# A change to a kernel

A Trainium2 kernel in raw Bass. Each change is traced through the code before it is run; then its result is given, and at the end why.

## The inputs

The reference program's inputs, by name, type and shape:

~~~text
x: float32 [6250, 128]
src: int32 [200000]
dst: int32 [200000]
edge_type_200: int32 [200000]
L0_gnn_emb_rel: float32 [200, 128]
L0_gnn_loop_weight: float32 [128, 128]
L0_gnn_attn_fc_w: float32 [128, 384]
L0_gnn_attn_fc2_w: float32 [1, 128]
L1_gnn_rel_embed: float32 [200, 128]
L1_gnn_W_r1: float32 [128, 128]
L1_gnn_W_sl1: float32 [128, 128]
L1_gnn_W_el1: float32 [128, 128]
L1_gnn_W_r2: float32 [128, 128]
L1_gnn_W_sl2: float32 [128, 128]
L1_gnn_W_el2: float32 [128, 128]
~~~

## The kernel

This version passes the check below. Parts that the changes do not touch are left out, as marked.

~~~python
from contextlib import ExitStack, contextmanager
import concourse.bass as bass
from concourse import mybir
F32 = mybir.dt.float32
BF16 = mybir.dt.bfloat16
I32 = mybir.dt.int32
ALU = mybir.AluOpType
ACT = mybir.ActivationFunctionType
AX = mybir.AxisListType.X
P = 128
N, D, R, E = 6250, 128, 200, 200000
TN = 125
NT = N // TN
PAIRS = NT // 2
C = 34
HC = C // 2
WIN = C * P
SAMP = 32
EP = 125
EW = E // EP
NS = EW // SAMP
NBMAX = -(-E // WIN)
PADW = -(-(NBMAX * WIN + WIN) // P)
PAD = P * PADW
NODST = 16383.0
HW = 132
GRP = 4
NG = -(-C // GRP)
L0_LINKS = 35
G = 5
KG = N // G
GB = 128
NGB = -(-KG // GB)
KGP = NGB * GB
GC = 2
GRAN = SAMP
GW = GC * P // GRAN
ROWP = 32
BG = 50
BD = BG * G
NB = KG // BG
HI = NT
CW = G * HI
RG = 5
NAB = 5
LEAD = 2
SLOPE = (1.0 / 8.0 + 1.0 / 3.0) / 2.0
EPS = 1e-5
assert NB * BG == KG and KG * G == N and BD == 2 * TN and (BG // 2) % NAB == 0 and 2 * CW <= 512 and CW <= 256
assert EP * EW == E and NS * SAMP == EW and NT * TN == N and PAIRS * 2 == NT
class Chain:
    def __init__(self, eng, sem, passed):
        self.passed = passed
        self.eng, self.sem, self.base, self.count = eng, sem, 0, 0
    def link(self, ins):
        ins.then_inc(self.sem, 1)
        self.count += 1
        self.eng.wait_ge(self.sem, self.base + self.count)
    def link_alone(self, ins):
        self.link(ins)
        self.eng.nop().then_inc(self.passed, 1)
    @contextmanager
    def turns(self, turn, each, turns):
        outer = self.base + self.count
        self.base, self.count = outer + turn * each, 0
        yield
        assert self.count == each, (self.count, each)
        self.base, self.count = outer + turns * each, 0
def build(nc, x, src, dst, etype, emb_rel, loop_w, fc_w, fc2_w, rel_emb, W_r, W_sl, W_el, out):
    ctx = ExitStack()
    with ctx:
        def sb(name, shape, dt=F32):
            return ctx.enter_context(nc.sbuf_tensor(name, shape, dt))
        def sem(name):
            return ctx.enter_context(nc.semaphore(name))
        def dram(name, shape, dt):
            return nc.dram_tensor(name, shape, dt, kind="Internal").ap()
        srcp, dstp, etp = (dram(n, (E + PAD,), I32) for n in ("src_padded", "dst_padded", "etype_padded"))
        rec = dram("edge_records", (E // GRAN + ROWP, 2 * GRAN), F32)
        starts = dram("group_starts", (KGP + NGB,), F32)
        table = [dram("rows0", (N, HW), F32), dram("rows1", (N, D), F32), dram("rows2", (N, D), F32)]
        arena = sb("arena", [P, 27680])
        arena_at = [0]
        def carve(shape, dt=F32):
            n = 1
            for d_ in shape[1:]:
                n *= d_
            n = n if dt in (F32, I32) else n // 2
            v_ = arena[:, arena_at[0]:arena_at[0] + n]
            arena_at[0] += n
            assert arena_at[0] <= 27680
            if dt != F32:
                v_ = v_.bitcast(dt)
            names = "abcd"[:len(shape) - 1]
            if len(names) > 1:
                v_ = v_.rearrange("p (%s) -> p %s" % (" ".join(names), " ".join(names)), **dict(zip(names[1:], shape[2:])))
            return v_
        res = sb("res", [P, NT, D])
        ys = sb("ys", [P, NT, D])
# ... lines 100 to 107 left out
        niso = sb("niso", [P, NT])
        rows = carve([P, 2, C, HW])
        srcw = sb("srcw", [P, 2, C], I32)
        dstw = sb("dstw", [P, 2, C], I32)
# ... lines 112 to 119 left out
        wexp = sb("wexp", [P, C + 1])
        hot = carve([P, C, P])
        hotb = carve([P, C, P], BF16)
        hotT = carve([P, C, P], BF16)
        toh = carve([P, C, R], BF16)
        xs = carve([P, NT, HW])
        arena_at[0] = 0
        AT = carve([P, 2, HI, BD], BF16)
        hs = carve([P, 3, NT, D], BF16)
        ohm = carve([P, RG, GC, CW], BF16)
        ohl = carve([P, RG, GC, P], BF16)
        idx = carve([P, 2 * GC, KGP], BF16)
        idxf = carve([P, 2, 2 * GC, BG])
        x1r = carve([P, 2, 2, D])
        arena_at[0] = 0
        recw = carve([P, NGB, GW, 2 * GRAN])
        recc = carve([P, 2, 2, GW * GRAN])
        rem = carve([P, 5, D])
        gmax = sb("gmax", [P, NG])
        bmax = sb("bmax", [P, 1])
        mrun = sb("mrun", [P, 2])
        mold = sb("mold", [P, 4])
        bm = sb("bm", [P, 2])
        bmr = sb("bmr", [P, 2, 2])
        bm3 = sb("bm3", [P, 3, 2], BF16)
        look = sb("look", [P, C, 2])
        acc = sb("acc", [P, 2, HW])
        cacc = sb("cacc", [P, 2, R])
        sT = sb("sT", [P, BD])
        gst_i = sb("gst_i", [P, 2, NGB], I32)
        gstf = sb("gstf", [P, 2, NGB])
        gidx = sb("gidx", [P, GW, NGB], I32)
        kcol = sb("kcol", [P, NGB])
# ... lines 153 to 194 left out
        bank = [ctx.enter_context(nc.psum_tensor(f"bank{i}", [P, 512], F32)) for i in range(8)]
        S = {}
        def s(name):
            if name not in S:
                S[name] = sem(name)
            return S[name]
        for name in ("recs_ready rec_stored padr_ready ld_src deg_ready pre_ps rp_ready rpT rpT_ready gst_stored st_pad "
                     "gst_loaded gi_ready wT_ready wT_ps idx_done ok_ps ok_ready tri_ready ld_w loads_x ld_dst ld_next "
                     "out_stored pads edges iotas consts nb_ready v3_ready vrb_ready vsd emb_t rrow_ps part_ready cnt_ps "
                     "lowT low_ps low_in dve_seq dve_passed pool_passed act_passed pool_c x_ready xt_ready mx_done mt_done "
                     "bm_ready lk_ready d_ready w_ready oh_ready mask_ready wm_ready acc_ready c_ready cc_ready ct_ready "
                     "ctc_ready er_ready er_done st_out sp_passed ").split():
            s(name)
        win = [sem(f"win{p}") for p in range(2)]
        win_free = [sem(f"win_free{p}") for p in range(2)]
        gath = [[sem(f"gath{p}{j}") for j in range(2)] for p in range(2)]
        wgat = [sem(f"wgat{b}") for b in range(NGB)]
        dense = [{n: sem(f"{n}_d{k}") for n in ("oh", "built", "ev", "dn", "st", "ou", "split", "x1_free", "seq")}
                 | {"x1": [sem(f"x1_d{k}{q}") for q in range(2)]} for k in range(2)]
        lay = [{"hot_ready": dense[k]["oh"], "acc_ready": dense[k]["dn"], "s_ready": dense[k]["st"], "sT_ready": dense[k]["built"],
                "sTc_ready": dense[k]["ev"], "o_ready": dense[k]["ou"],
                "win": [sem(f"win_{k}{p}") for p in range(2)],
                "win_free": [sem(f"win_free_{k}{p}") for p in range(2)],
                "gath": [[sem(f"gath_{k}{p}{j}") for j in range(2)] for p in range(2)]} for k in range(2)]
        ph = [{n: sem(f"{n}_ph{k}") for n in ("nsrc", "staged", "tp", "xt", "mp", "nd", "stored")
               + (("var", "rs") if k < 2 else ())} for k in range(3)]
        block = ctx.enter_context(nc.Block())
        def windows(eng, nb):
            @contextmanager
            def loop():
                with eng.Fori(0, PAIRS) as i:
                    with eng.Fori(0, nb) as b:
                        yield i, b, i * nb + b
            return loop()
        def at(t, q, i):
            return t[:, bass.ds(2 * i + q, 1), :].rearrange("p a f -> p (a f)")
        def window_list(a, start):
            return a[bass.ds(start, WIN)].rearrange("(p c) -> p c", c=C)
        @block.sync
        def _(sp):
            sp.dma_start(dall[0:EP, 0:EW], dst.rearrange("(p e) -> p e", p=EP)).then_inc(s("ld_dst"), 16)
# ... lines 236 to 255 left out
            nb = sp.value_load(plan_i[0:1, NT:NT + 1], min_val=1, max_val=NBMAX)
            def load_windows(win, free, x1=False):
                with windows(sp, nb) as (i, b, n):
                    for p in range(2):
                        first = sp.value_load(plan_i[0:1, bass.ds(2 * i + p, 1)], min_val=0, max_val=E)
                        sp.wait_ge(free[p], n + 1)
                        for a, w in ((srcp, srcw), (dstp, dstw), (etp, etw)):
                            sp.dma_start(w[:, p, :], window_list(a, first + b * WIN)).then_inc(win[p], 16)
                        if x1:
                            sp.dma_start(x1r[0:TN, p, 0, :], table[1][bass.ds((2 * i + p) * TN, TN)]).then_inc(win[p], 16)
            load_windows(win, win_free)
            sp.wait_ge(s("st_pad"), 1)
            sp.dma_start(starts[KG:KGP + NGB].rearrange("(a n) -> a n", a=1), part[0:1, 0:KGP + NGB - KG]).then_inc(s("gst_stored"), 16)
            sp.wait_ge(s("rpT_ready"), 1)
            sp.dma_start(starts[0:KG].rearrange("(t g) -> t g", g=TN // G), sT[0:NT, 0:TN // G]).then_inc(s("gst_stored"), 16)
            sp.wait_ge(s("gst_stored"), 32)
            for j in range(2):
                sp.dma_start(gstf[:, j, :], starts[j:j + KGP].rearrange("(b p) -> p b", p=GB),
                             allow_slow_non_contiguous=True).then_inc(s("gst_loaded"), 16)
            sp.wait_ge(s("ok_ready"), 1)
            ok = sp.value_load(ok_i[0:1, 0:1], min_val=0, max_val=1)
            for k in range(2):
                sp.wait_ge(ph[k + 1]["nsrc"], NT)
                sp.dma_start(table[k + 1].rearrange("(t p) f -> p t f", p=TN), ys[0:TN, :, :]).then_inc(ph[k + 1]["stored"], 16)
                if k == 1:
                    sp.wait_ge(ph[1]["stored"], 16)
                    with sp.If(ok):
                        def load_x1(B, q, n):
                            sp.wait_ge(dense[1]["x1_free"], n + 1)
                            sp.dma_start(x1r[0:TN, q, :, :], table[1][bass.ds(B * BD, BD)].rearrange("(h p) f -> p h f", p=TN))\
                                .then_inc(dense[1]["x1"][q], 16)
                        with sp.Fori(0, NB // 2) as i:
                            for q in range(2):
                                load_x1(2 * i + q, q, 2 * i + q)
                        load_x1(NB - 1, 0, NB - 1)
                    with sp.Else():
                        load_windows(lay[k]["win"], lay[k]["win_free"], True)
                else:
                    with sp.If(ok):
                        sp.nop().then_inc(s("sp_passed"), 1)
                    with sp.Else():
                        load_windows(lay[k]["win"], lay[k]["win_free"])
            sp.wait_ge(s("st_out"), 1)
            sp.dma_start(out.rearrange("(t p) f -> p t f", p=TN), ys[0:TN, :, :]).then_inc(s("out_stored"), 16)
            sp.wait_ge(s("out_stored"), 16)
        @block.gpsimd
        def _(pool):
            pool.memset(padz[:, 0:PADW], 0).then_inc(s("pads"), 1)
            pool.memset(padz[:, PADW:2 * PADW], int(NODST)).then_inc(s("pads"), 1)
            pool.iota(iota_i[:], [[1, 256]], base=0, channel_multiplier=0).then_inc(s("iotas"), 1)
            pool.iota(thr_i[:], [[TN, NT + 1]], base=0, channel_multiplier=0).then_inc(s("iotas"), 1)
            pool.iota(kcol_i[:], [[CW * GB, NGB]], base=0, channel_multiplier=CW).then_inc(s("iotas"), 1)
            pool.iota(jw_i[:], [[WIN, NBMAX]], base=0, channel_multiplier=0).then_inc(s("iotas"), 1)
            pool.memset(ident[:], 0.0).then_inc(s("pool_c"), 1)
            pool.wait_ge(s("pool_c"), 1)
# ... lines 311 to 317 left out
            for p in range(2):
                pool.nop().then_inc(win_free[p], 1)
                for k in range(2):
                    pool.nop().then_inc(lay[k]["win_free"][p], 1)
            for k in range(3):
                pool.nop().then_inc(ph[k]["tp"], 2)
            def stage_rows(k, source):
                with pool.Fori(0, PAIRS) as i:
                    for q in range(2):
                        if k > 0:
                            pool.wait_ge(ph[k]["nsrc"], 2 * i + q + 1)
                        pool.wait_ge(ph[k]["tp"], 2 * i + q + 1)
                        pool.tensor_copy(stage[:, q, :], source[:, bass.ds(2 * i + q, 1), 0:D].rearrange("p a f -> p (a f)"))\
                            .then_inc(ph[k]["staged"], 1)
            pool.wait_ge(s("loads_x"), 16)
# ... lines 333 to 335 left out
            def gather(tab, width, stored, win, gath, n0, lists=48):
                pool.wait_ge(stored, 16)
                with windows(pool, nb) as (i, b, n):
                    for p in range(2):
                        pool.wait_ge(win[p], (n + 1) * lists)
                        pool.nop().then_inc(s("pool_passed"), 1)
                        for c in range(C):
                            pool.indirect_dma_start(
                                out=rows[:, p, c, 0:width], out_offset=None, in_=tab,
                                in_offset=bass.IndirectOffsetOnAxis(ap=srcw[:, p, c:c + 1], axis=0)
                            ).then_inc(gath[p][c // HC], 16)
# ... lines 347 to 349 left out
            for b in range(NGB):
                for j in range(GW):
                    pool.indirect_dma_start(
                        out=recw[:, b, j, :], out_offset=None, in_=rec,
                        in_offset=bass.IndirectOffsetOnAxis(ap=gidx[:, j, b:b + 1], axis=0)).then_inc(wgat[b], 16)
            pool.wait_ge(s("ok_ready"), 1)
            ok = pool.value_load(ok_i[0:1, 0:1], min_val=0, max_val=1)
            for k in range(2):
                with pool.If(ok):
                    pool.nop().then_inc(s("pool_passed"), 1)
                with pool.Else():
                    gather(table[k + 1], D, ph[k + 1]["stored"], lay[k]["win"], lay[k]["gath"], k + 1, 48 + 16 * k)
        @block.scalar
        def _(act):
# ... lines 364 to 373 left out
            def node_phase(k):
                with act.Fori(0, PAIRS) as i:
                    if k > 0:
                        for q in range(2):
                            act.wait_ge(ph[k]["nsrc"], 2 * i + q + 1)
                            act.wait_ge(ph[k]["tp"], 2 * i + q + 1)
                            act.activation(stage[:, q, :], at(ys, q, i), ACT.Copy).then_inc(ph[k]["staged"], 1)
                    for q in range(2):
                        act.wait_ge(ph[k]["tp"], 2 * i + q + 3)
                        act.activation(nT[:, q, :], bank[q][:, 0:P], ACT.Copy).then_inc(ph[k]["xt"], 1)
            node_phase(0)
            with windows(act, nb) as (i, b, n):
                for p in range(2):
                    t = 2 * n + p
# ... lines 388 to 398 left out
                    act.wait_ge(s("er_ready"), t + 1)
                    act.activation(erT[:, bass.ds((2 * i + p) * TN, TN)], bank[6][:, 0:TN], ACT.Copy).then_inc(s("er_done"), 1)
            act.wait_ge(ph[1]["var"], 2)
            act.activation(rstd[:], mv[:, :, 1], ACT.Sqrt, bias=epst[:, 0:1]).then_inc(ph[1]["rs"], 1)
            act.activation(norm[:], degs[:], ACT.Sqrt).then_inc(ph[1]["rs"], 1)
            node_phase(1)
            for b in range(NGB):
                act.wait_ge(s("wT_ps"), b + 1)
                act.activation(idx[:, :, b * GB:(b + 1) * GB], bank[4 + b % 2][:, :].rearrange("p (m g) -> p m g", g=GB), ACT.Copy)\
                    .then_inc(s("idx_done"), 1)
            act.wait_ge(s("ok_ready"), 1)
            ok = act.value_load(ok_i[0:1, 0:1], min_val=0, max_val=1)
            for k in range(2):
                if k == 1:
                    node_phase(2)
                with act.If(ok):
                    X = dense[k]
                    def block(B, q):
                        act.wait_ge(X["dn"], B + 1)
                        for m in range(BG // 2):
                            act.wait_ge(X["built"], B * BG + 2 * m + 2 + RG)
                            act.activation(AT[:, q, :, 2 * m * G:2 * m * G + 2 * G],
                                           bank[m % NAB][:, 0:2 * CW].rearrange("p (d h) -> p h d", h=HI), ACT.Copy).then_inc(X["ev"], 1)
                    with act.Fori(0, NB // 2) as i:
                        for q in range(2):
                            block(2 * i + q, q)
                    block(NB - 1, 0)
                with act.Else():
                    act.nop().then_inc(s("act_passed"), 1)
            act.wait_ge(ph[0]["var"], 1)
            act.activation(rstd[:], mv[:, :, 1], ACT.Sqrt, bias=epst[:, 0:1]).then_inc(ph[0]["rs"], 1)
        @block.tensor
        def _(pe):
            pe.wait_ge(s("consts"), 2)
            pe.wait_ge(s("part_ready"), 1)
            pe.matmul(bank[7][0:1, 0:NT + 2], ones[0:EP, 0:1], part[0:EP, :], start=True, stop=True).then_inc(s("cnt_ps"), 1)
            pe.wait_ge(s("ld_w"), 16 * 14)
            for j in range(3):
                m = pe.matmul(bank[4][:, j:j + 1], wfc[:, j * D:(j + 1) * D], w2[:, 0:1], start=True, stop=True)
            m.then_inc(s("v3_ready"), 1)
            pe.transpose(bank[5][:, 0:P], embr[:, 0, :], ident[:])
            pe.transpose(bank[5][:, P:R], embr[0:R - P, 1, :], ident[0:R - P, 0:R - P]).then_inc(s("emb_t"), 1)
            pe.wait_ge(s("vrb_ready"), 1)
            pe.matmul(bank[6][:, 0:R], vrb[:], embT[:], start=True, stop=True).then_inc(s("rrow_ps"), 1)
            def node_phase(k, rhs, width):
                with pe.Fori(0, PAIRS) as i:
                    for q in range(2):
                        pe.wait_ge(ph[k]["staged"], 2 * i + q + 1)
                        pe.transpose(bank[q][:, 0:P], stage[:, q, :], ident[:]).then_inc(ph[k]["tp"], 1)
                    for q in range(2):
                        pe.wait_ge(ph[k]["xt"], 2 * i + q + 1)
                        pe.wait_ge(ph[k]["nd"], 2 * i + q + 1)
                        pe.matmul(bank[2 + q][:, 0:width], nT[:, q, :], rhs, start=True, stop=True).then_inc(ph[k]["mp"], 1)
            pe.wait_ge(s("vsd"), 1)
            pe.wait_ge(s("loads_x"), 16)
# ... lines 454 to 456 left out
            pe.wait_ge(s("low_in"), 1)
            pe.matmul(bank[4][:, 256:257], ones[0:1, :], lows[0:1, 2:3], start=True, stop=True).then_inc(s("low_ps"), 1)
            pe.wait_ge(s("nb_ready"), 1)
            nb = pe.value_load(plan_i[0:1, NT:NT + 1], min_val=1, max_val=NBMAX)
            with windows(pe, nb) as (i, b, n):
                for p in range(2):
                    t = 2 * n + p
# ... lines 464 to 489 left out
                    pe.wait_ge(s("ctc_ready"), 2 * t + 2)
                    pe.matmul(bank[6][:, 0:P], relr[:, 0, :], cT[:, 0, :], start=True, stop=False)
                    pe.matmul(bank[6][:, 0:P], relr[0:R - P, 1, :], cT[0:R - P, 1, :], start=False, stop=True).then_inc(s("er_ready"), 1)
            pe.wait_ge(s("deg_ready"), 1)
            pe.matmul(bank[7][:, 0:NT], tri[0:TN, :], degt[0:TN, :], start=True, stop=True)
            pe.matmul(bank[7][:, 64:64 + NT], ones[0:TN, :], degt[0:TN, :], start=True, stop=True).then_inc(s("pre_ps"), 1)
            pe.wait_ge(s("rp_ready"), 1)
            pe.wait_ge(s("er_done"), nb * NT)
            pe.transpose(bank[6][:, 0:P], tmp[:, 0, :], ident[:]).then_inc(s("rpT"), 1)
            pe.wait_ge(s("ok_ps"), 1)
            pe.matmul(bank[6][0:1, 256:257], ones[:, 0:1], fin[:, 0:1], start=True, stop=True).then_inc(s("ok_ps"), 1)
            node_phase(1, wself[:, 0, :], 2 * D)
            for b in range(NGB):
# ... lines 503 to 511 left out
            for k in range(2):
                if k == 1:
                    node_phase(2, wself[:, 1, :], 2 * D)
                with pe.If(ok):
                    X = dense[k]
                    pe.wait_ge(ph[k + 1]["mp"], NT)
                    pe.wait_ge(ph[k + 1]["nd"], NT + 2)
                    def build(B, g):
                        m, half = g // 2, g % 2
                        pe.wait_ge(X["oh"], B * BG + g + 1)
                        if half == 0:
                            pe.wait_ge(X["ev"], B * (BG // 2) + m + 1)
                        for c in range(GC):
                            r = pe.matmul(bank[m % NAB][:, half * CW:(half + 1) * CW], ohl[:, g % RG, c, :], ohm[:, g % RG, c, :],
                                          start=(c == 0), stop=(c == GC - 1))
                        r.then_inc(X["built"], 1)
                    def product(B, q, h):
                        if h == 0:
                            pe.wait_ge(X["ev"], (B + 1) * (BG // 2) + NAB)
                        for j in range(3):
                            r = pe.matmul(bank[5 + q][:, 0:BD], hs[0:TN, j, h, :], AT[0:TN, q, h, :],
                                          start=(h == 0 and j == 0), stop=(h == HI - 1 and j == 2))
                        if h == HI - 1:
                            r.then_inc(X["dn"], 1)
                    def project(B):
                        pe.wait_ge(X["st"], B + 1)
                        for hh in range(2):
                            r = pe.matmul(bank[7][0:TN, hh * D:(hh + 1) * D], sT[:, hh * TN:(hh + 1) * TN], wr[:, k, :],
                                          start=True, stop=True)
                        r.then_inc(X["ou"], 1)
                    def block(B, q, before):
                        for g in range(BG + LEAD):
                            if g < BG:
                                build(B, g)
                            if g == 12 and before >= 2:
                                project(B - 2)
                            if g >= LEAD and before >= 1:
                                product(B - 1, 1 - q, g - LEAD)
                    block(0, 0, 0)
                    pe.wait_ge(X["split"], 1)
                    block(1, 1, 1)
                    with pe.Fori(1, NB // 2) as i:
                        for q in range(2):
                            block(2 * i + q, q, 2)
                    block(NB - 1, 0, 2)
                    for h in range(HI):
                        product(NB - 1, 0, h)
                    project(NB - 2)
                    project(NB - 1)
                with pe.Else():
                    L = lay[k]
                    with windows(pe, nb) as (i, b, n):
                        for p in range(2):
                            t = 2 * n + p
                            for c in range(C):
                                if c % HC == 0:
                                    pe.wait_ge(L["gath"][p][c // HC], (n + 1) * (16 * HC))
                                pe.wait_ge(L["hot_ready"], t * C + c + 1)
                                m = pe.matmul(bank[3 + p][:, 0:D], hot[:, c, :], rows[:, p, c, 0:D], start=(c == 0), stop=(c == C - 1))
                            m.then_inc(L["acc_ready"], 1)
                            pe.wait_ge(L["s_ready"], t + 1)
                            pe.transpose(bank[5][:, 0:P], agg[:], ident[:]).then_inc(L["sT_ready"], 1)
                            pe.wait_ge(L["sTc_ready"], t + 1)
                            pe.matmul(bank[6][0:TN, 0:D], sT[:, 0:TN], wr[:, k, :], start=True, stop=True).then_inc(L["o_ready"], 1)
        @block.vector
        def _(v):
            ch = Chain(v, s("dve_seq"), s("dve_passed"))
# ... lines 579 to 652 left out
            for k in range(3):
                v.nop().then_inc(ph[k]["nd"], 2)
            v.nop().then_inc(s("mx_done"), 2)
            v.nop().then_inc(s("mt_done"), 2)
            with v.Fori(0, PAIRS) as i:
                for q in range(2):
# ... lines 659 to 673 left out
            LINKS = 2 * L0_LINKS
            with windows(v, nb) as (i, b, n), ch.turns(n, LINKS, nb * PAIRS):
                for p in range(2):
# ... lines 677 to 689 left out
                    def reduce_group(g):
                        w = min(GRP, C - g * GRP)
                        v.wait_ge(s("xt_ready"), t * NG + g + 1)
                        return v.tensor_reduce(gmax[:, g:g + 1], bank[g % 2][:, 0:w * P], AX, ALU.max).then_inc(s("mx_done"), 1)
                    for g in range(NG):
                        for c in range(g * GRP, min(C, g * GRP + GRP)):
# ... lines 696 to 704 left out
                    def max_of(o, top):
                        link(v.scalar_tensor_tensor(mold[:, 2:3], top, low[:, 1:2], bt, ALU.add, ALU.add))
                        link(v.scalar_tensor_tensor(o, mold[:, 2:3], 0.01, mold[:, 2:3], ALU.mult, ALU.max))
# ... lines 708 to 710 left out
                    max_of(bm[:, 1:2], mrun[:, p:p + 1])
                    v.nop().then_inc(s("dve_passed"), 1)
                    link(v.tensor_copy(bm[:, 0:1], bt))
                    link(v.tensor_copy(bm3[:, 0, :], bm[:]))
# ... lines 715 to 740 left out
                    v.wait_ge(s("acc_ready"), t + 1)
                    v.nop().then_inc(win_free[p], 1)
                    link(v.tensor_tensor(fin[:, 0:1], wexp[:, C:C + 1], first, ALU.mult))
                    link(v.scalar_tensor_tensor(acc[:, p, 0:D + 2], acc[:, p, 0:D + 2], fin[:, 0:1], bank[3][:, 0:D + 2], ALU.mult, ALU.add))
# ... lines 745 to 762 left out
                    link_alone(v.tensor_copy(at(mv, p, i), fin[:, 6:8]))
            v.nop().then_inc(ph[1]["var"], 2)
            v.nop().then_inc(s("deg_ready"), 1)
            v.memset(part[0:1, :], float(E)).then_inc(s("st_pad"), 1)
            v.wait_ge(s("pre_ps"), 1)
# ... lines 768 to 787 left out
            def layer_norm(k):
                v.wait_ge(ph[k]["rs"], 2 if k == 1 else 1)
                if k == 1:
                    v.reciprocal(norm[:], norm[:])
                link_alone(v.reciprocal(rstd[:], rstd[:]))
                with v.Fori(0, PAIRS) as i:
                    for q in range(2):
                        tl = bass.ds(2 * i + q, 1)
                        v.tensor_scalar(at(ys, q, i), at(ys, q, i), mv[:, tl, 0:1].rearrange("p a f -> p (a f)"), rstd[:, tl],
                                        ALU.subtract, ALU.mult).then_inc(ph[k]["nsrc"], 1)
            def self_messages(k):
                with v.Fori(0, PAIRS) as i, ch.turns(i, 2, PAIRS):
                    for q in range(2):
                        tl = bass.ds(2 * i + q, 1)
                        v.wait_ge(ph[k + 1]["mp"], 2 * i + q + 1)
                        link(v.tensor_scalar(tmp[:, q, :], bank[2 + q][:, D:2 * D], niso[:, tl], None, ALU.mult))
                        v.scalar_tensor_tensor(at(res, q, i), bank[2 + q][:, 0:D], iso[:, tl], tmp[:, q, :],
                                               ALU.mult, ALU.add).then_inc(ph[k + 1]["nd"], 1)
                v.wait_ge(ph[k + 1]["nd"], NT + 2)
            layer_norm(1)
            self_messages(0)
            for b in range(NGB):
                v.wait_ge(wgat[b], 16 * GW)
                if b >= 2:
                    v.wait_ge(s("wT_ps"), b - 1)
                for m in range(2):
                    w = recw[:, b, :, m * GRAN:(m + 1) * GRAN]
                    o = recc[:, b % 2, m, :].rearrange("p (j r) -> p j r", r=GRAN)
                    r = v.tensor_scalar(o, w, kcol[:, b:b + 1], None, ALU.subtract) if m == 0 else v.tensor_copy(o, w)
                r.then_inc(s("wT_ready"), 1)
            v.wait_ge(s("idx_done"), NGB)
            ok = v.value_load(ok_i[0:1, 0:1], min_val=0, max_val=1)
            def dense_layer(k):
                X = dense[k]
                dc = Chain(v, X["seq"], s("dve_passed"))
                v.nop().then_inc(X["built"], RG)
                v.nop().then_inc(X["ev"], NAB)
                v.nop().then_inc(X["dn"], 2)
                v.nop().then_inc(X["x1_free"], 2)
                for j in range(0, NT, 5):
                    part_ = slice(j, j + 5)
                    dc.link(v.tensor_copy(hs[:, 0, part_, :], ys[:, part_, :]))
                    dc.link(v.tensor_tensor(rem[:], ys[:, part_, :], hs[:, 0, part_, :], ALU.subtract))
                    dc.link(v.tensor_copy(hs[:, 1, part_, :], rem[:]))
                    dc.link(v.tensor_tensor(hs[:, 2, part_, :], rem[:], hs[:, 1, part_, :], ALU.subtract))
                v.nop().then_inc(X["split"], 1)
                def one_hots(B, q, g):
                    v.wait_ge(X["built"], B * BG + g + 1)
                    for c in range(GC):
                        v.tensor_scalar(ohm[:, g % RG, c, :], iotab[:, 0:CW], idxf[:, q, c, g:g + 1], None, ALU.is_equal)
                        r = v.tensor_scalar(ohl[:, g % RG, c, :], iotab[:, 0:P], idxf[:, q, GC + c, g:g + 1], None, ALU.is_equal)
                    r.then_inc(X["oh"], 1)
                def sums(B, q):
                    v.wait_ge(X["dn"], B + 3)
                    v.tensor_tensor(sT[:], bank[5 + q][:, 0:BD], erT[:, bass.ds(B * BD, BD)], ALU.add).then_inc(X["st"], 1)
                def finish(B, q):
                    tl = bass.ds(B * 2, 2)
                    t2 = tmp[0:TN, :, :]
                    v.wait_ge(X["ou"], B + 1)
                    dc.link(v.tensor_tensor(t2, bank[7][0:TN, 0:2 * D].rearrange("p (h f) -> p h f", h=2),
                                            norm[0:TN, tl][:, :, None].broadcast_to([TN, 2, D]), ALU.mult))
                    dc.link(v.tensor_tensor(t2, t2, res[0:TN, tl, :], ALU.add))
                    if k == 0:
                        dc.link(v.scalar_tensor_tensor(ys[0:TN, tl, :], t2, SLOPE, t2, ALU.mult, ALU.max))
                        return
                    t3 = x1r[0:TN, q, :, :]
                    dc.link(v.scalar_tensor_tensor(t2, t2, SLOPE, t2, ALU.mult, ALU.max))
                    v.wait_ge(X["x1"][q], B_count(B, q))
                    dc.link(v.tensor_tensor(t2, t2, t3, ALU.add))
                    v.nop().then_inc(X["x1_free"], 1)
                    v.tensor_scalar(ys[0:TN, tl, :], t2, 1.0, None, ALU.mult)
                    for hh in range(2):
                        dc.link_alone(v.bn_stats(stat[0:TN, :], tmp[0:TN, hh, :]))
                        dc.link_alone(v.bn_aggr(fin[0:TN, 6:8], stat[0:TN, :]))
                        dc.link_alone(v.tensor_copy(mv[0:TN, bass.ds(B * 2 + hh, 1), :].rearrange("p a f -> p (a f)"), fin[0:TN, 6:8]))
                def B_count(B, q):
                    return (turn_of(B) + 1) * 16
                def turn_of(B):
                    return B // 2 if isinstance(B, int) else halves[0]
                halves = [None]
                def block(B, q, before, half_before=None):
                    dc.link_alone(v.tensor_copy(idxf[:, q, :, :], idx[:, :, bass.ds(B * BG, BG)]))
                    for g in range(BG):
                        one_hots(B, q, g)
                        if before >= 2 and g == 4:
                            sums(B - 2, q)
                        if before >= 2 and g == 20:
                            halves[0] = half_before
                            finish(B - 2, q)
                block(0, 0, 0)
                block(1, 1, 1)
                each = 2 * (1 + (3 if k == 0 else 10))
                with v.Fori(1, NB // 2) as i, dc.turns(i - 1, each, NB // 2 - 1):
                    for q in range(2):
                        block(2 * i + q, q, 2, i - 1)
                block(NB - 1, 0, 2)
                for B, q in ((NB - 2, 1), (NB - 1, 0)):
                    sums(B, q)
                    finish(B, q)
            def gathered_layer(k):
                L = lay[k]
                gc = Chain(v, dense[k]["seq"], s("dve_passed"))
                with windows(v, nb) as (i, b, n), gc.turns(n, 2 * (4 + 4 * k), nb * PAIRS):
                    for p in range(2):
                        t = 2 * n + p
                        tl = bass.ds(2 * i + p, 1)
                        v.wait_ge(L["win"][p], (n + 1) * (48 + 16 * k))
                        gc.link(v.tensor_scalar(dl[:], dstw[:, p, :], thr[:, tl], None, ALU.subtract))
                        for c in range(C):
                            v.tensor_scalar(hot[:, c, :], iota[:, 0:P], dl[:, c:c + 1], None, ALU.is_equal).then_inc(L["hot_ready"], 1)
                        v.wait_ge(L["acc_ready"], t + 1)
                        gc.link(v.scalar_tensor_tensor(acc[:, p, 0:D], acc[:, p, 0:D], later[:, bass.ds(b, 1)], bank[3 + p][:, 0:D],
                                                       ALU.mult, ALU.add))
                        v.tensor_copy(agg[:], acc[:, p, 0:D]).then_inc(L["s_ready"], 1)
                        v.wait_ge(L["sT_ready"], t + 1)
                        v.tensor_tensor(sT[:, 0:TN], bank[5][:, 0:TN], erT[:, bass.ds((2 * i + p) * TN, TN)], ALU.add)\
                            .then_inc(L["sTc_ready"], 1)
                        v.wait_ge(L["o_ready"], t + 1)
# ... lines 906 to 909 left out
                        if k == 0:
                            gc.link(v.scalar_tensor_tensor(yt, t0, SLOPE, t0, ALU.mult, ALU.max))
                        else:
                            gc.link(v.scalar_tensor_tensor(t1, t0, SLOPE, t0, ALU.mult, ALU.max))
                            gc.link(v.tensor_tensor(t0, x1r[0:TN, p, 0, :], t1, ALU.add))
# ... lines 915 to 917 left out
                            gc.link_alone(v.tensor_copy(mv[0:TN, tl, :].rearrange("p a f -> p (a f)"), fin[0:TN, 6:8]))
                        v.nop().then_inc(L["win_free"][p], 1)
            for k in range(2):
                if k == 1:
                    v.nop().then_inc(ph[2]["nsrc"], NT)
                    self_messages(1)
                v.wait_ge(ph[k + 1]["stored"], 16)
                with v.If(ok):
                    dense_layer(k)
                with v.Else():
                    gathered_layer(k)
            v.nop().then_inc(ph[0]["var"], 1)
            layer_norm(0)
            v.wait_ge(ph[0]["nsrc"], NT)
            v.nop().then_inc(s("st_out"), 1)
_INS = ['x', 'src', 'dst', 'edge_type_200', 'L0_gnn_emb_rel', 'L0_gnn_loop_weight', 'L0_gnn_attn_fc_w', 'L0_gnn_attn_fc2_w',
        'L1_gnn_rel_embed', 'L1_gnn_W_r1', 'L1_gnn_W_sl1', 'L1_gnn_W_el1', 'L1_gnn_W_r2', 'L1_gnn_W_sl2', 'L1_gnn_W_el2']
def kernel(**inputs):
# ... lines 936 to 941 left out
    for name in _INS:
        v = _np.ascontiguousarray(inputs[name])
        arrays[f"in_{name}_dram"] = v
        a[name] = nc.dram_tensor(f"in_{name}_dram", v.shape, _mybir.dt.from_np(v.dtype), kind="ExternalInput").ap()
    out = nc.dram_tensor("out_0_dram", (N, D), F32, kind="ExternalOutput").ap()
# ... lines 947 to 953 left out
~~~

## The check

Each version is built for the chip and then run in the instruction-level simulator with its race detector on. The run must end, and the outputs must be finite and agree with the reference within bounds. A version can fail by a data race, a semaphore race, a deadlock, NaN or inf, wrong values, a read of memory that it has not written, or a refusal by the build. The simulator fills memory that was never written with NaN and refuses most reads of bytes that still belong to an earlier tile.

## Change 1, to the kernel above

~~~diff
--- before.py
+++ after.py
@@ -78,6 +78,7 @@
         srcp, dstp, etp = (dram(n, (E + PAD,), I32) for n in ("src_padded", "dst_padded", "etype_padded"))
         rec = dram("edge_records", (E // GRAN + ROWP, 2 * GRAN), F32)
         starts = dram("group_starts", (KGP + NGB,), F32)
+        counts = dram("counts", (NB, TN, HI * BD), BF16)
         table = [dram("rows0", (N, HW), F32), dram("rows1", (N, D), F32), dram("rows2", (N, D), F32)]
         arena = sb("arena", [P, 27680])
         arena_at = [0]
@@ -134,7 +135,7 @@
         arena_at[0] = 0
         recw = carve([P, NGB, GW, 2 * GRAN])
         recc = carve([P, 2, 2, GW * GRAN])
-        rem = carve([P, 5, D])
+        rem = ohm[:, 0:3, :, :].rearrange("p a b c -> p (a b c)")[:, 0:10 * D].bitcast(F32).rearrange("p (a b) -> p a b", b=D)
         gmax = sb("gmax", [P, NG])
         bmax = sb("bmax", [P, 1])
         mrun = sb("mrun", [P, 2])
@@ -208,6 +209,8 @@
         win = [sem(f"win{p}") for p in range(2)]
         win_free = [sem(f"win_free{p}") for p in range(2)]
         gath = [[sem(f"gath{p}{j}") for j in range(2)] for p in range(2)]
+        at_stored = [sem(f"at_stored{q}") for q in range(2)]
+        at_loaded = [sem(f"at_loaded{q}") for q in range(2)]
         wgat = [sem(f"wgat{b}") for b in range(NGB)]
         dense = [{n: sem(f"{n}_d{k}") for n in ("oh", "built", "ev", "dn", "st", "ou", "split", "x1_free", "seq")}
                  | {"x1": [sem(f"x1_d{k}{q}") for q in range(2)]} for k in range(2)]
@@ -280,19 +283,32 @@
                 if k == 1:
                     sp.wait_ge(ph[1]["stored"], 16)
                     with sp.If(ok):
-                        def load_x1(B, q, n):
+                        sp.wait_ge(dense[0]["dn"], NB + 2)
+                        for q in range(2):
+                            sp.wait_ge(at_stored[q], 16 * ((NB + 1 - q) // 2 + 1))
+                        def load_block(B, q, n):
+                            sp.wait_ge(dense[1]["dn"], n + 1)
+                            sp.dma_start(AT[0:TN, q, :, :].rearrange("p h d -> p (h d)"),
+                                         counts[bass.ds(B, 1)].rearrange("a p c -> (a p) c")).then_inc(at_loaded[q], 16)
                             sp.wait_ge(dense[1]["x1_free"], n + 1)
                             sp.dma_start(x1r[0:TN, q, :, :], table[1][bass.ds(B * BD, BD)].rearrange("(h p) f -> p h f", p=TN))\
                                 .then_inc(dense[1]["x1"][q], 16)
                         with sp.Fori(0, NB // 2) as i:
                             for q in range(2):
-                                load_x1(2 * i + q, q, 2 * i + q)
-                        load_x1(NB - 1, 0, NB - 1)
+                                load_block(2 * i + q, q, 2 * i + q)
+                        load_block(NB - 1, 0, NB - 1)
                     with sp.Else():
                         load_windows(lay[k]["win"], lay[k]["win_free"], True)
                 else:
                     with sp.If(ok):
-                        sp.nop().then_inc(s("sp_passed"), 1)
+                        def store_counts(B, q):
+                            sp.wait_ge(dense[0]["ev"], (B + 1) * (BG // 2) + NAB)
+                            sp.dma_start(counts[bass.ds(B, 1)].rearrange("a p c -> (a p) c"),
+                                         AT[0:TN, q, :, :].rearrange("p h d -> p (h d)")).then_inc(at_stored[q], 16)
+                        with sp.Fori(0, NB // 2) as i:
+                            for q in range(2):
+                                store_counts(2 * i + q, q)
+                        store_counts(NB - 1, 0)
                     with sp.Else():
                         load_windows(lay[k]["win"], lay[k]["win_free"])
             sp.wait_ge(s("st_out"), 1)
@@ -413,16 +429,22 @@
                     node_phase(2)
                 with act.If(ok):
                     X = dense[k]
-                    def block(B, q):
+                    def block(B, q, half):
                         act.wait_ge(X["dn"], B + 1)
+                        act.wait_ge(at_stored[q], 16 * (half + 1))
                         for m in range(BG // 2):
                             act.wait_ge(X["built"], B * BG + 2 * m + 2 + RG)
                             act.activation(AT[:, q, :, 2 * m * G:2 * m * G + 2 * G],
                                            bank[m % NAB][:, 0:2 * CW].rearrange("p (d h) -> p h d", h=HI), ACT.Copy).then_inc(X["ev"], 1)
-                    with act.Fori(0, NB // 2) as i:
+                    if k == 0:
                         for q in range(2):
-                            block(2 * i + q, q)
-                    block(NB - 1, 0)
+                            act.nop().then_inc(at_stored[q], 16)
+                        with act.Fori(0, NB // 2) as i:
+                            for q in range(2):
+                                block(2 * i + q, q, i)
+                        block(NB - 1, 0, NB // 2)
+                    else:
+                        act.nop().then_inc(s("act_passed"), 1)
                 with act.Else():
                     act.nop().then_inc(s("act_passed"), 1)
             act.wait_ge(ph[0]["var"], 1)
@@ -526,7 +548,7 @@
                                           start=(c == 0), stop=(c == GC - 1))
                         r.then_inc(X["built"], 1)
                     def product(B, q, h):
-                        if h == 0:
+                        if h == 0 and k == 0:
                             pe.wait_ge(X["ev"], (B + 1) * (BG // 2) + NAB)
                         for j in range(3):
                             r = pe.matmul(bank[5 + q][:, 0:BD], hs[0:TN, j, h, :], AT[0:TN, q, h, :],
@@ -547,17 +569,33 @@
                                 project(B - 2)
                             if g >= LEAD and before >= 1:
                                 product(B - 1, 1 - q, g - LEAD)
-                    block(0, 0, 0)
-                    pe.wait_ge(X["split"], 1)
-                    block(1, 1, 1)
-                    with pe.Fori(1, NB // 2) as i:
-                        for q in range(2):
-                            block(2 * i + q, q, 2)
-                    block(NB - 1, 0, 2)
-                    for h in range(HI):
-                        product(NB - 1, 0, h)
-                    project(NB - 2)
-                    project(NB - 1)
+                    if k == 0:
+                        block(0, 0, 0)
+                        pe.wait_ge(X["split"], 1)
+                        block(1, 1, 1)
+                        with pe.Fori(1, NB // 2) as i:
+                            for q in range(2):
+                                block(2 * i + q, q, 2)
+                        block(NB - 1, 0, 2)
+                        for h in range(HI):
+                            product(NB - 1, 0, h)
+                        project(NB - 2)
+                        project(NB - 1)
+                    else:
+                        def loaded_block(B, q, half, before=True):
+                            pe.wait_ge(at_loaded[q], 16 * (half + 1))
+                            for h in range(HI):
+                                product(B, q, h)
+                                if h == 12 and before:
+                                    project(B - 1)
+                        pe.wait_ge(X["split"], 1)
+                        loaded_block(0, 0, 0, False)
+                        loaded_block(1, 1, 0)
+                        with pe.Fori(1, NB // 2) as i:
+                            for q in range(2):
+                                loaded_block(2 * i + q, q, i)
+                        loaded_block(NB - 1, 0, NB // 2)
+                        project(NB - 1)
                 with pe.Else():
                     L = lay[k]
                     with windows(pe, nb) as (i, b, n):
@@ -820,8 +858,9 @@
             def dense_layer(k):
                 X = dense[k]
                 dc = Chain(v, X["seq"], s("dve_passed"))
-                v.nop().then_inc(X["built"], RG)
-                v.nop().then_inc(X["ev"], NAB)
+                if k == 0:
+                    v.nop().then_inc(X["built"], RG)
+                    v.nop().then_inc(X["ev"], NAB)
                 v.nop().then_inc(X["dn"], 2)
                 v.nop().then_inc(X["x1_free"], 2)
                 for j in range(0, NT, 5):
@@ -874,9 +913,19 @@
                         if before >= 2 and g == 20:
                             halves[0] = half_before
                             finish(B - 2, q)
+                if k == 1:
+                    def loaded_block(B, q, half):
+                        halves[0] = half
+                        sums(B, q)
+                        finish(B, q)
+                    with v.Fori(0, NB // 2) as i, dc.turns(i, 2 * 10, NB // 2):
+                        for q in range(2):
+                            loaded_block(2 * i + q, q, i)
+                    loaded_block(NB - 1, 0, NB // 2)
+                    return
                 block(0, 0, 0)
                 block(1, 1, 1)
-                each = 2 * (1 + (3 if k == 0 else 10))
+                each = 2 * (1 + 3)
                 with v.Fori(1, NB // 2) as i, dc.turns(i - 1, each, NB // 2 - 1):
                     for q in range(2):
                         block(2 * i + q, q, 2, i - 1)
~~~

### Trace

1. Hunks in order.
- New DRAM tensor `counts` (NB, TN, HI*BD) = (25, 125, 12500) bf16.
- `rem` moves from arena offset `recw`+`recc` to a float32 view of `ohm[:, 0:3]`.
- Four new semaphores: `at_stored[0..1]`, `at_loaded[0..1]`.
- SP, k=1: waits on `dense[0]["dn"]` and `at_stored`, then `load_block` loads `AT[0:TN, q]` from `counts` and `x1r`. SP, k=0: `store_counts` stores `AT[0:TN, q]` after `ev`.
- ACT: `block` also waits on `at_stored[q]`; two nops add 16 each to `at_stored`; for k=1 only a nop remains.
- PE `product`: the `ev` wait only for k=0.
- PE k=1: `loaded_block` waits on `at_loaded[q]`, runs products, `project(B - 1)` at h=12; no `build`.
- DVE: credits on `built`, `ev` only for k=0.
- DVE k=1: `sums`, `finish` per block, 10 links each; `each` becomes 8.

Constants: KG=1250, NB=25, BG//2=25, HI=50, BD=250, CW=250, KGP=1280.

2. Arena layout in words. `AT` 0..12500, `hs` 12500..22100, `ohm` 22100..23350, `ohl` 23350..23990, `idx` 23990..26550, `idxf` ..26950, `x1r` ..27462. `recw` is 10*8*64 = 5120, `recc` 1024, so the old `rem` lay at 6144..6784, inside `AT[:, 0]` and `AT[:, 1]` (q=1 starts at 6250). The new `rem` takes 1280 of 1500 bf16 elements, 640 words at 22100..22740, shape [128, 5, 128], word-aligned. It no longer overlaps `AT`, which SP now loads while DVE splits `hs`.

3. Does the new `rem` collide with `ohm` users? For k=0, the split runs on DVE with every instruction through `dc.link`, so it has completed before `one_hots` writes `ohm`. For k=1, DVE has passed `v.wait_ge(X["ou"], B + 1)` for B=24 of layer 0. That increment sits on the last `project` matmul, which follows every `build`, and the Trainium skill ("TensorE: Matmul & The Clock Gate") states that matmuls start and end in program order. All PE reads of `ohm` are therefore done before `rem` is rewritten.

4. `at_stored` counts in layer 0. ACT issues the nops (16 each) before its first activation; a store needs `ev` >= 25+5 = 30, which needs ACT's activations, so the nop increment precedes every store increment. Block 0 waits `at_stored[0]` >= 16 (nop). Block 2 (half 1) waits 32 = nop + store 0. Block 24 waits 16*13 = 208 = nop + stores 0, 2, .., 22. Can two stores share the semaphore in flight? Store B+2 needs `ev` from ACT block B+2, which itself waited for store B in full. One store per q at a time.

5. Does the store read finished data? Store B waits `ev` >= 25(B+1)+5: credit 5 plus 25 activations per block, each with its own increment. B=24: 630, the final value. ACT writes all 128 partitions and all 250 columns (25 steps of 10), so `AT[0:125, q]` is written. SP reaches these stores after the `table[1]` store is issued, which needs only `ph[1]["nsrc"]`; no cycle arises. Both sides are 125 rows of 25000 contiguous bytes, bf16 to bf16, so no cast is asked of the SP queue.

6. SP entering layer 1. `dense[0]["dn"]` ends at 2+25 = 27 = NB+2. `at_stored[0]`: 16*(26//2+1) = 224 = nop + 13 stores. `at_stored[1]`: 16*(25//2+1) = 208 = nop + 12 stores. Both match, so `counts` is complete and layer-0 reads of `AT` are over before the first load.

7. Loads against products. Load B waits `dense[1]["dn"]` >= B+1; with credit 2 that means product B-2 has finished, the previous reader of `AT[:, q]`. PE waits `at_loaded[q]` >= 16(half+1): block 0 16, block 1 16, block 2 (i=1) 32, block 24 208 = 13 loads on q=0. Load B+2 needs product B, which waited for load B, so one load per semaphore is in flight. Products read only `AT[0:TN]`, exactly the loaded rows.

8. Deadlock through `x1_free`? SP order: AT B, x1 B (needs `finish(B-2)` past its add), AT B+1. `finish(B-2)` needs `project(B-2)`, issued at h=12 of block B-1, which needs load B-1, already issued. `finish(B)` waits `x1[q]` >= `B_count`: in the loop `halves[0] = i` gives 16(i+1); B=24 is an int, 13*16 = 208. For q=1 the last is i=11, 192 = 12 loads. The chain advances on every trip.

9. `bank[5+q]`. Product B+2 overwrites the bank that `sums(B)` reads. Block B+1 contains `project(B)`, which waits `st` >= B+1, i.e. `sums(B)` done, and it comes before block B+2. At the end, block 24 (q=0) follows block 23 with `project(22)`. `sums(B)` waits `dn` >= B+3 = 2+(B+1), product B complete. While `sums(B)` reads bank 5+q, PE writes bank 6-q or 7, different banks. The `start=True` of `project` is in bank 7 and does not touch the open group in bank 5+q.

10. `sT`. `sums(B+1)` rewrites `sT`, read by `project(B)`. On DVE `finish(B)` comes first and waits `ou` >= B+1, closing that reuse. `project(B)` waits `st` >= B+1 before reading.

11. `bank[7]`. `project(B+1)` writes the bank that `finish(B)` reads in its first linked instruction. `project(B+1)` waits `st` >= B+2, raised by `sums(B+1)`, which DVE issues after that link has been waited on. `project(24)` waits `st` >= 25, and `finish(24)` waits `ou` >= 25 = 25 projects (0..23 in blocks 1..24, then 24).

12. Link counts. `finish` for k=1: two links, then the leaky step, then the add, then 2*3 `link_alone` = 10; two blocks per trip give 20, as `dc.turns(i, 2 * 10, NB // 2)` asserts. The base after the split is 40, after the loop 40+240 = 280. For k=0: one `idxf` link plus three, 2*4 = 8, as before. Inside `finish`, the unlinked `ys` write reads `tmp` and is followed by linked instructions on DVE before the next `tmp` write; the Trainium skill ("PSUM — Partial Sum Buffer") gives the VectorE queue as strict FIFO, and this sequence is unchanged.

13. Removed waits for k=1: `oh`, `built`, `ev` lose both producers and waiters, and their credits go too. `split` is now awaited before block 0, covering `hs`. `hs` layer-1 writes follow layer 0's last `ou`, after all layer-0 products. `idx` is unread in layer 1. The semaphore total grows by four; the printed names sum to about 64+8+10+22+16+25 = 145 plus 4, against the 256 on the core, of which some are reserved. Parts of `gathered_layer` and `kernel` are left out; the printed lines there use neither `rem` nor the new names.

14. Weighing. No count disagrees and no buffer reuse lacks an ordering line. The riskiest new accesses are the SP load into `AT[:, q]` over PE's reads, closed by `sp.wait_ge(dense[1]["dn"], n + 1)`, and ACT's overwrite of `AT` during the store, closed by `act.wait_ge(at_stored[q], 16 * (half + 1))`. Residual risk lies in `at_stored` being raised by both an ACT nop and SP DMAs, which step 4 found ordered, and in the build of the 25000-byte-row DMAs. The version is expected to pass.

Verdict before the run: it passes the check (chance of passing: 80 in 100).

### Result

The version passed the check.

## Why change 1 passed

A near version failed with a data race:

~~~text
RaceCondition: Single-core race (core 0)
WRITE(arena) without proper synchronization with prior op WRITE(arena) that updates at_loaded0 to 16, but this WRITE only waited on at_loaded0 >= 0. The prior op is SDMA packets on HWDGE queue of SP (qSPDynamicHW) engines 0,1,2,3,4 (#194 on engine 0).
Prior Instruction I-298 :  SP DMACopy out=[dt.bfloat16@arena_set:[[55360, 125], [1, 12500]], R64[SP_bcreg0_lo:SP_bcreg0_hi]] in=[dt.bfloat16@counts_set:R[SP_tmp_296][[12500, 125], [1, 12500]], R64[SP_bcreg0_lo:SP_bcreg0_hi]] queue=qSPDynamicHW mode=Copy oob_is_err=True cce_op=AluOpType.bypass single_packet=False ant_dge_precooked=True  update:S[at_loaded0]+=16
[cut]
~~~

From that version to this one:

~~~diff
--- before.py
+++ after.py
@@ -136,5 +136,5 @@
         recw = carve([P, NGB, GW, 2 * GRAN])
         recc = carve([P, 2, 2, GW * GRAN])
-        rem = carve([P, 5, D])
+        rem = ohm[:, 0:3, :, :].rearrange("p a b c -> p (a b c)")[:, 0:10 * D].bitcast(F32).rearrange("p (a b) -> p a b", b=D)
         gmax = sb("gmax", [P, NG])
         bmax = sb("bmax", [P, 1])
~~~

The tightest spot is `rem`. In layer 1 the `hs` split on VectorE now runs while SP loads `AT[0:TN, q]` from `counts`. Past SP's earlier waits (`ph[2]["nsrc"]`, `ph[1]["stored"]`, `dense[0]["dn"]`, `at_stored`), none of which covers this split, load 0 waits only `dense[1]["dn"]` >= 1, met by `v.nop().then_inc(X["dn"], 2)` just before the split, and VectorE never waits on `at_loaded`.

The near version kept `rem = carve([P, 5, D])`, placed after `recw` (5120 words) and `recc` (1024): words 6144..6784, overlapping `AT[:, 0]` (0..6250) and `AT[:, 1]`. The message names the prior write, I-298, the SP load of 125 rows of 12500 bf16 that raises `at_loaded0`. The second write is cut; it is likely `v.tensor_tensor(rem[:], ys[:, part_, :], hs[:, 0, part_, :], ALU.subtract)`. The message shows the fault: these two writes to the same `arena` bytes need an ordering wait.

The original kernel had the same `carve` line. There only ScalarE wrote `AT`, after `built`, which followed `one_hots`, which followed the linked split.

The new line puts `rem` at words 22100..22740 inside `ohm`, clear of `AT` (0..12500). In layer 0 the linked split ends before `one_hots` writes `ohm`; in layer 1 nothing builds, and `v.wait_ge(X["ou"], B + 1)` at B=24 of layer 0 follows the last PE read. Not run on a chip.

The trace in hindsight. The forecast was right. Steps 2 and 3 decided it: they placed the old `rem` at 6144..6784 inside `AT`, the new one at 22100..22740, and ordered it against the users of `ohm`; the near version's race confirms that overlap as the real hazard. Step 13's semaphore sum leaves out any names in left-out lines. The pass settles step 14's two doubts for the build and the simulator only: the ACT nop sharing `at_stored` with SP stores, and the 25000-byte-row DMAs.

To carry over. When a change lets a DMA fill an arena view earlier than its old writer did, compute the offsets of every view carved over the same bytes, scratch such as `rem` included, and check that each reader and writer of those bytes is ordered with the DMA (for example, it waits on the DMA's semaphore, directly or through another engine that did, or the DMA is issued only after a wait that covers it) or lies outside its range.
